# A change to a kernel

A Trainium2 kernel in raw Bass. Each change is traced through the code before it is run; then its result is given, and at the end why.

## The kernel

This version passes the check below. Parts that the changes do not touch are left out, as marked.

~~~python
from contextlib import ExitStack
import concourse.bass as bass
from concourse import mybir
F32 = mybir.dt.float32
BF16 = mybir.dt.bfloat16
I32 = mybir.dt.int32
ALU = mybir.AluOpType
ACT = mybir.ActivationFunctionType
AX = mybir.AxisListType.X
P = 128
EPS = 1e-5
NEG = -1e30
BAD_ROW = 1 << 20
class Chain:
    def __init__(self, eng, sem):
        self.eng, self.sem, self.n = eng, sem, 0
    def after(self, ins):
        ins.then_inc(self.sem, 1)
        self.n += 1
    def sync(self):
        self.eng.wait_ge(self.sem, self.n)
    def link(self, ins):
        self.after(ins)
        self.sync()
    def restart(self):
        self.sync()
        self.eng.sem_clear(self.sem)
        self.n = 0
def build(nc, d, out, sorted0, sorted1, ydram):
    B, S, C = d["L0_attn_x"].shape
    E = d["L0_ffn_router_w"].shape[0]
    F = d["L1_ffn_w1"].shape[2]
    NK = d["L0_attn_Wk"].shape[0]
    LAT = d["L1_attn_wgq"].shape[1]
    H, LH, HD, W, NL = 16, 8, 8, 32, 64
    T = S // P
    NT = B * T
    FC = F // P
    ROW = C + 2
    NT0 = sorted0.shape[0] // P
    NT1 = sorted1.shape[0] // P
    NT1U = NT1 - 1
    NB = S // W
    G = 4
# ... lines 45 to 49 left out
    y_v = ydram.rearrange("(k n p) c -> p k n c", p=P, k=2)
    ctx = ExitStack()
    with ctx:
        def sb(name, shape, dt=F32):
            return ctx.enter_context(nc.sbuf_tensor(name, shape, dt))
        def sem(name):
            return ctx.enter_context(nc.semaphore(name))
        x_all = sb("x_all", [P, NT, C])
        xr_all = sb("xr_all", [P, NT, ROW])
        xnT_all = sb("xnT_all", [C, B * (W + S)])
        w2 = sb("w2", [P, E * FC, C])
        b1T = sb("b1T", [P, E * FC])
        b2_bc = sb("b2_bc", [P, E, C])
# ... lines 63 to 66 left out
        ident = sb("ident", [P, P])
# ... lines 68 to 114 left out
        gate = sb("gate", [P, 2, NT])
# ... lines 116 to 125 left out
        expert = sb("expert", [P, 2, NT1], I32)
# ... lines 127 to 132 left out
        SPACE = 20620
        arena = sb("arena", [P, SPACE + E * F])
        w1 = arena[:, SPACE:SPACE + E * F].rearrange("p (e f) -> p e f", e=E)
        at, limit = [0], [SPACE]
        def start_views(n=0):
            at[0] = n
        def view(n, parts=P, dt=F32):
            a = arena[0:parts, at[0]:at[0] + n]
            at[0] += n
            assert at[0] <= limit[0], at[0]
            return a if dt == F32 else a.bitcast(dt)
        psum = ctx.enter_context(nc.psum_tensor("psum", [P, 8, 512], F32))
# ... lines 145 to 151 left out
        s_chain = sem("s_chain")
# ... lines 153 to 158 left out
        s_phase = sem("s_phase")
# ... lines 160 to 166 left out
        s_rt = sem("s_rt")
        s_rex = sem("s_rex")
        s_rps = sem("s_rps")
        s_slot = sem("s_slot")
        s_sc = sem("s_sc")
# ... lines 172 to 177 stand in the diff
            eng.drain().then_inc(s_phase, 1)
            eng.wait_ge(s_phase, 3 * n)
        def xnT(b, lo=0, hi=S):
            return xnT_all[:, b * (W + S) + W + lo:b * (W + S) + W + hi]
# ... lines 182 to 190 left out
        def load_list(eng, sem_, pairs):
            for dst, src in pairs:
                eng.dma_start(dst, src).then_inc(sem_, 16)
        def x_loads(sp):
            for b in range(B):
                sp.dma_start(x_all[:, b * T:(b + 1) * T, :], x_v[:, b * T:(b + 1) * T, :]).then_inc(s_x[b], 16)
# ... lines 197 to 214 left out
        def late_loads(sp):
            def prefill(dst, sem_):
                v = dst.rearrange("(n p) c -> p n c", p=P)
                sp.dma_start(v, pre_row.unsqueeze(1).to_broadcast([P, dst.shape[0] // P, ROW])).then_inc(sem_, 16)
# ... lines 219 to 389 left out
        def norm_dve(v, layer):
            def statistics(i):
                ch = Chain(v, s_chain)
                tiles = [i * 2 * T + t for t in range(2 * T)]
                if layer:
                    for t, n in enumerate(tiles):
                        if t % T == 0:
                            v.wait_ge(s_yl[t // T], 16 * (i + 1))
                        xt = flat(x_all, n)
# ... lines 399 to 415 left out
                v.tensor_scalar(rs, rs, 1.0 / C, EPS, ALU.mult, ALU.add).then_inc(s_stat, 1)
                ch.restart()
            def rows(i):
                ch = Chain(v, s_chain)
                m, rs = (a[:, i * 2 * T:(i + 1) * 2 * T] for a in (mean, rstd))
                v.wait_ge(s_root, NP2 * layer + i + 1)
# ... lines 422 to 424 left out
                for b in (2 * i, 2 * i + 1):
                    for t in range(T):
                        n = b * T + t
                        ins = v.tensor_scalar(xr_all[:, n, 0:C], flat(x_all, n), rstd[:, n:n + 1], mean[:, n:n + 1],
                                              ALU.mult, ALU.add)
                    ins.then_inc(s_xn, 1)
# ... lines 431 to 440 left out
            v.wait_ge(s_lg, B * (layer + 1))
# ... lines 442 to 447 left out
        def norm_pe(pe, layer):
            def stage(pe, prev, cur):
# ... lines 450 to 458 left out
                if prev:
                    b = batch(prev)
                    pe.wait_ge(s_xT, b + (B * layer + 1))
# ... lines 462 to 466 left out
        def norm_act(act, layer):
            def root(i):
                rs = rstd[:, i * 2 * T:(i + 1) * 2 * T]
                act.wait_ge(s_stat, i + (NP2 * layer + 1))
                act.activation(rs, rs, ACT.Sqrt).then_inc(s_root, 1)
            def channels(i):
                for b in (2 * i, 2 * i + 1):
                    act.wait_ge(s_tp, B * layer + b + 1)
                    act.activation(xnT(b), psum[:, b % 2, :], ACT.Copy).then_inc(s_xT, 1)
            root(0)
            root(1)
# ... lines 478 to 486 stand in the diff
            ch = Chain(v, s_chain)
            nt = NT1 if layer else NT0
            v.wait_ge(s_lgu, layer + 1)
            ch.link(v.tensor_reduce(top[:, :], lg[:, :, :], AX, ALU.max))
            ch.after(v.tensor_tensor(ra[:, :, :], lg[:, :, :], bc_e(top[:, :]), ALU.subtract))
            ch.sync()
            v.engine_nop().then_inc(s_rt, 1)
# ... lines 494 to 509 left out
            v.engine_nop().then_inc(s_rt, 1)
            v.wait_ge(s_rex, layer + 1)
# ... lines 512 to 517 left out
            v.wait_ge(s_rps, layer + 1)
# ... lines 519 to 522 left out
            step = 1
# ... lines 524 to 531 left out
            v.engine_nop().then_inc(s_rt, 1)
# ... lines 533 to 538 left out
            step = 1
# ... lines 540 to 559 left out
        def routing_act(act, layer):
            act.wait_ge(s_rt, 3 * layer + 1)
            act.activation(ex[:, :, :], ra[:, :, :], ACT.Exp).then_inc(s_rex, 1)
        def routing_pe(pe, layer):
            pe.wait_ge(s_rt, 3 * layer + 2)
            m = mb[:, :, :].rearrange("p t e -> p (t e)")
            pe.matmul(psum[:, 6, 0:NT * E], lower[:, :], m, start=True, stop=True)
            pe.matmul(psum[:, 7, 0:NT * E], onesb[:, 0:P], m, start=True, stop=True).then_inc(s_rps, 1)
        def scatter_pool(g, layer, choice, dst):
# ... lines 569 to 574 stand in the diff
                elif t < 2 * B:
                    g.wait_ge(a_zqr, 2 + t // 2)
                g.indirect_dma_start(out=dst, out_offset=bass.IndirectOffsetOnAxis(ap=slot[:, choice, t:t + 1], axis=0),
                                     in_=xr_all[:, t, :], in_offset=None, bounds_check=dst.shape[0] - 1,
                                     oob_is_err=False).then_inc(s_sc, 16)
# ... lines 580 to 621 left out
        (g_xTp, g_xTr, g_yp, g_yr) = (sem(n) for n in "g_xTp g_xTr g_yp g_yr".split())
# ... lines 623 to 635 left out
        def group_load(sp, g):
# ... lines 637 to 643 left out
            for j in range(4):
                e = sp.value_load(expert[0:1, 0, 4 * g + j:4 * g + j + 1], min_val=0, max_val=E - 1)
                sp.dma_start(g_w[g % 2][:, j, :, :].rearrange("p a c -> p (a c)"),
                             mix0_e[:, bass.ds(e, 1), :, :].rearrange("p o a c -> p (o a c)")).then_inc(
# ... lines 648 to 690 left out
        def group_pool(g, n):
# ... lines 692 to 697 left out
            for j in range(4):
                g.indirect_dma_start(out=ydram, out_offset=bass.IndirectOffsetOnAxis(
                    ap=g_id[r][:, j:j + 1], axis=0), in_=g_y[r][:, j, :], in_offset=None,
                    bounds_check=ydram.shape[0] - 1, oob_is_err=False).then_inc(g_sc[r], 16)
# ... lines 702 to 826 left out
        def state_act(act, three, two, one, mid, behind):
# ... lines 828 to 832 left out
            if three:
                b, r = batch(three), three[0] % 2
                act.wait_ge(b_rl, b + 1)
                for t in range(T):
                    ins = act.activation(a_on[:, t, :], a_o[r][:, t, :], ACT.Identity, bias=a_nb[:, t:t + 1],
                                         scale=a_rl[:, t:t + 1])
# ... lines 839 to 847 left out
            if one:
                b, r = batch(one), one[0] % 2
                act.wait_ge(b_g, b + 1)
                act.activation(a_G.rearrange("p k c -> p (k c)"), psum[:, 0, 0:2 * NG],
                               ACT.Copy).then_inc(b_gs, 1)
# ... lines 853 to 857 left out
        def state_dve(v, three, two, one, mid, behind):
            ch = Chain(v, s_chain)
            if three:
                v.wait_ge(b_sq, batch(three) + 1)
                ch.link(v.reciprocal(a_rl[:, :], a_ve[:, :]))
                v.scalar_tensor_tensor(out=a_nb[:, :], in0=mv4[:, :, 0], scalar=-1.0, in1=a_rl[:, :], op0=ALU.mult,
                                       op1=ALU.mult).then_inc(b_rl, 1)
# ... lines 865 to 869 left out
            if two:
# ... lines 871 to 879 left out
                v.tensor_tensor(a_bd, a_s[:, 0, :], bmask[:, :, :].rearrange("p h e -> p (h e)"),
                                ALU.mult).then_inc(b_bd, 1)
# ... lines 882 to 884 left out
            if one:
                b, r = batch(one), one[0] % 2
                v.scalar_tensor_tensor(out=a_kh[r].rearrange("p t k (h e) -> p (t k h) e", e=HD),
                                       in0=a_uk[:, bass.ds(b * 2 * S, 2 * S)].rearrange("p (n e) -> p n e", e=HD),
                                       scalar=1.0, in1=a_kn[:, :].unsqueeze(2).to_broadcast([P, NKN, HD]),
                                       op0=ALU.add, op1=ALU.mult).then_inc(b_kh, 1)
# ... lines 891 to 913 left out
        def state_pool(g, three, two, one, mid, behind):
            if three:
# ... lines 916 to 918 left out
                xb = x_all[:, bass.ds(b * T, T), :]
                g.tensor_tensor(xb, xb, a_w.rearrange("p (t c) -> p t c", t=T), ALU.add).then_inc(b_xu, 1)
# ... lines 921 to 923 left out
        def states(eng, stage):
# ... lines 925 to 928 left out
            for k in range(B + 2):
                mid, behind = None, None
                if k > FIRST and nxt <= NGR:
                    mid, nxt = nxt, nxt + 1
                if (k - FIRST) % 2 == (1 if k > FIRST else 0) and k >= FIRST and nxt < NGR:
# ... lines 934 to 1062 stand in the diff
            for b in range(B):
                if b >= 2:
                    sp.wait_ge(s_yu, b - 1)
                sp.dma_start(yl[b % 2], y_v[:, 0, b * T:(b + 1) * T, :]).then_inc(s_yl[b % 2], 16)
        start_views()
        W2 = 2 * W
        XP = W + S
        HE = G * (HD + 1)
        c_kz = [view(G * XP).rearrange("p (h n) -> p h n", h=G) for _ in range(2)]
        c_gq = [view(S) for _ in range(2)]
# ... lines 1073 to 1085 stand in the diff
        c_t = [view(T * 2 * H).rearrange("p (a n) -> p a n", a=2) for _ in range(2)]
        c_mx = view(H)
        c_lmx = view(LH)
        c_rs = view(2 * H)
        c_lrs = view(2 * LH)
        c_v = [view((NB + 1) * G * HE).rearrange("p (n g h e) -> p n g h e", n=NB + 1, g=G, h=G) for _ in range(2)]
        c_q = [mix0[:, k * S:(k + 1) * S] for k in range(2)]
# ... lines 1093 to 1095 left out
        first = ["Q", "K", "V", "G", "GX", "GQ"]
        even = ["L0", "L1", "T0", "T1", "-remT", "LT0", "LT1", "-remo", "O0", "+Q", "+K"]
        odd = ["L2", "L3", "T2", "T3", "-cbT", "LT2", "LT3", "O1", "-out", "+V", "+G", "+GX", "+GQ"]
        def ring_uses():
            seq = [(n, 0) for n in first]
            for b in range(B):
                for n in even + odd:
                    owner = b + (n[0] == "+") - (n[0] == "-")
                    if 0 <= owner < B:
# ... lines 1105 to 1110 stand in the diff
        (c_init, c_xpr, c_sr, c_sxr, c_pr, c_lpr, c_cbr) = (
            sem(n) for n in "c_init c_xpr c_sr c_sxr c_pr c_lpr c_cbr".split())
        def slot_of(name, b):
            k = uses_of[name, b]
            return psum[:, 4 + k % 4, :], r_rdy[k % 4], r_free[k % 4], k // 4 + 1
        def filled(eng, name, b):
            o, rdy, free, n = slot_of(name, b)
            eng.wait_ge(rdy, n)
            return o, free
        def emptied(eng, name, b):
            _, _, free, n = slot_of(name, b)
            eng.wait_ge(free, n)
        def attn1_init(g):
            ch = Chain(g, s_pool)
            g.sem_clear(s_pool)
            g.wait_ge(s_phase, 3)
            for r in range(2):
                g.wait_ge(g_sc[r], 64 * (NGR // 2))
            step = S // NL
            for r in range(2):
# ... lines 1131 to 1141 left out
                ch.link(g.memset(c_v[r], 0.0))
                for h in range(G):
                    ch.link(g.memset(c_v[r][W * h:W * h + W, :, :, h, HD:HD + 1], 1.0))
# ... lines 1145 to 1151 stand in the diff
                    pe.wait_ge(free, n - 1)
                return o, rdy
            def project(name, b):
# ... lines 1155 to 1182 left out
            def scores(u):
# ... lines 1184 to 1249 left out
            def remote(name, b):
# ... lines 1251 to 1263 left out
                elif name == "cbT":
                    pe.wait_ge(c_cbr, b + 1)
                    o, rdy = begin(name, b)
                    for t in range(T):
                        mm = pe.transpose(o[:, t * P:(t + 1) * P], c_cb[:, t * C:(t + 1) * C], ident[:, :])
                else:
                    emptied(pe, "cbT", b)
                    o, rdy = begin(name, b)
                    for t in range(T):
# ... lines 1273 to 1286 stand in the diff
                transposes(b, 1)
                remote("remT", b - 1)
                scores(2 * b + 1)
                latent_transposes(b, 0)
                latent_transposes(b, 1)
                remote("remo", b - 1)
# ... lines 1293 to 1299 left out
                scores(2 * b + 2)
                remote("cbT", b - 1)
                latent_transposes(b, 2)
                latent_transposes(b, 3)
                values(b, 1)
# ... lines 1305 to 1313 stand in the diff
                    act.activation(c_q[b % 2], o, ACT.Copy).then_inc(free, 1)
            def keys(b):
                if b < B:
                    o, free = filled(act, "K", b)
                    for h in range(G):
                        ins = act.activation(c_kz[b % 2][:, h, W:XP], o, ACT.Copy, scale=head_m[:, h:h + 1])
                    ins.then_inc(free, 1)
            def window_values(b):
                if b < B:
                    o, free = filled(act, "V", b)
                    for h in range(G):
                        row = slice(W * h, W * h + W)
                        ins = act.activation(c_v[b % 2][row, 1:NB + 1, :, h, 0:HD],
                                             o[row, :].rearrange("p (n g e) -> p n g e", n=NB, g=G), ACT.Copy)
                    ins.then_inc(free, 1)
            def gates(b):
                if b < B:
                    o, free = filled(act, "G", b)
                    act.activation(c_t[b % 2].rearrange("p a n -> p (a n)"), o[:, 0:T * 2 * H], ACT.Tanh,
                                   scale=0.5).then_inc(free, 1)
            def pooled_rows(b):
                if b < B:
                    act.wait_ge(c_xpr, 2 * b + 1)
                    act.activation(c_xp8.rearrange("p (n h) -> p n h", h=LH),
                                   c_xp.unsqueeze(2).to_broadcast([C, NL, LH]), ACT.Copy).then_inc(c_xpr, 1)
            def latent_queries(b):
                if b < B:
                    o, free = filled(act, "GQ", b)
                    act.activation(c_gq[b % 2][0:LAT, :], o[0:LAT, :], ACT.Copy).then_inc(free, 1)
            def probs(b, t):
                if b >= B:
                    return
                j = b * T + t
                act.wait_ge(c_sxr, j + 1)
                if j >= 2:
                    filled(act, f"T{(t - 2) % T}", b - (t < 2))
                act.activation(c_p[t % 2], c_sx[t % 2], ACT.Exp).then_inc(c_pr, 1)
            def latent_probs(b, t):
                emptied(act, f"L{t}", b)
# ... lines 1353 to 1358 stand in the diff
            def remote(name, b):
                if b >= 0:
# ... lines 1361 to 1376 stand in the diff
                latent_turned(b, 0)
                latent_turned(b, 1)
                probs(b, 2)
                probs(b, 3)
                queries(b + 1)
                keys(b + 1)
                pooled_rows(b + 1)
                latent_probs(b, 2)
                latent_probs(b, 3)
                remote("cbT", b - 1)
                latent_turned(b, 2)
                latent_turned(b, 3)
                probs(b + 1, 0)
                probs(b + 1, 1)
# ... lines 1391 to 1399 stand in the diff
                    v.tensor_reduce(c_xp, xnT(b).rearrange("p (n e) -> p n e", n=NL), AX, ALU.add).then_inc(c_xpr, 1)
            def latent_operands(b):
                if b < B:
                    o, free = filled(v, "GX", b)
                    v.tensor_tensor(c_gk[b % 2][0:LAT, :, :],
                                    o[0:LAT, G * LAT:G * LAT + NL].unsqueeze(2).to_broadcast([LAT, NL, LH]),
                                    gk_m[:, 0:LH].unsqueeze(1).to_broadcast([LAT, NL, LH]), ALU.mult)
                    v.tensor_tensor(c_gv[b % 2][:, :, :, 0:HD],
                                    o[:, 0:G * LAT].rearrange("p (j h e) -> p j h e", j=G, h=LH),
                                    gm[:, :].unsqueeze(1).unsqueeze(3).to_broadcast([P, G, LH, HD]),
                                    ALU.mult).then_inc(free, 1)
            def window_softmax(u):
                if u >= 2 * B:
                    return
                v.wait_ge(c_sr, u + 1)
                for tt in range(2):
                    j = 2 * u + tt
                    sv = psum[:, 0:G, tt * 256:(tt + 1) * 256].rearrange("p g (h c m) -> p g h c m", h=G, c=2)
                    cur = sv[:, :, :, 1, :]
                    ch.link(v.copy_predicated(cur, later[:, :].bitcast(I32).unsqueeze(1).unsqueeze(1)
                                              .to_broadcast([P, G, G, W]), sv[:, :, :, 0, :]))
                    mx = c_mx.rearrange("p (g h) -> p g h", g=G)
                    ch.link(v.tensor_reduce(mx, cur, AX, ALU.max))
                    if j >= 2:
                        v.wait_ge(c_pr, j - 1)
                    v.tensor_tensor(c_sx[tt].rearrange("p (g h m) -> p g h m", g=G, h=G), cur,
                                    mx.unsqueeze(3).to_broadcast([P, G, G, W]), ALU.subtract).then_inc(c_sxr, 1)
                    v.wait_ge(c_sxr, j + 1)
            def latent_softmax(b, t):
                o, free = filled(v, f"L{t}", b)
                n = (t + 1) * 16
                sv = o[:, 0:n * LH].rearrange("p (n h) -> p n h", h=LH)
# ... lines 1432 to 1435 left out
                v.tensor_tensor(c_lsx[t % 2][:, 0:n * LH].rearrange("p (n h) -> p n h", h=LH), sv,
                                c_lmx.unsqueeze(1).to_broadcast([P, n, LH]), ALU.subtract).then_inc(free, 1)
                v.wait_ge(free, slot_of(f"L{t}", b)[3])
            def split(b, t):
                o, free = filled(v, f"T{t}", b)
                ov = o.rearrange("p (g q) -> p g q", g=G)
                for part, m in ((c_pp, m_prev), (c_pc, m_cur)):
                    ins = v.tensor_tensor(part[t % 2].rearrange("p (g q) -> p g q", g=G), ov,
                                          m[:, :, :].rearrange("p k q -> p (k q)").unsqueeze(1).to_broadcast([P, G, P]),
                                          ALU.mult)
                ins.then_inc(free, 1)
            def normalise(b, s):
                o, free = filled(v, f"O{s}", b)
# ... lines 1449 to 1458 left out
                v.tensor_tensor(c_rem[:, 2 * s * LAT:2 * (s + 1) * LAT].rearrange("p (n e) -> p n e", e=HD),
                                lv[:, :, 0:HD], c_lrs.unsqueeze(2).to_broadcast([P, 2 * LH, HD]),
                                ALU.mult).then_inc(free, 1)
                v.wait_ge(free, slot_of(f"O{s}", b)[3])
            def joined(b):
                if b < 0:
                    return
                o, free = filled(v, "remo", b)
                v.scalar_tensor_tensor(out=c_cb.rearrange("p (n e) -> p n e", e=HD),
                                       in0=c_t[b % 2][:, 1, :].unsqueeze(2).to_broadcast([P, T * H, HD]), scalar=1.0,
                                       in1=o.rearrange("p (n e) -> p n e", e=HD), op0=ALU.add,
                                       op1=ALU.mult).then_inc(free, 1)
                v.wait_ge(free, slot_of("remo", b)[3])
                v.tensor_tensor(c_cb, c_cb, c_lg, ALU.add).then_inc(c_cbr, 1)
            def onto_stream(b):
# ... lines 1474 to 1486 stand in the diff
                split(b, 1)
                joined(b - 1)
                window_softmax(2 * b + 1)
                normalise(b, 0)
                pooled(b + 1)
                latent_softmax(b, 2)
                latent_softmax(b, 3)
                split(b, 2)
                split(b, 3)
                window_softmax(2 * b + 2)
# ... lines 1497 to 1559 stand in the diff
            x_loads(sp)
            late_loads(sp)
            group_loads(sp)
            sp.wait_ge(s_phase, 3)
            sp.wait_ge(b_xu, 1 + B)
            y0_loads(sp)
            sp.dma_start(w1, d["L1_ffn_w1"].rearrange("e h f -> h e f")).then_inc(s_w3, 16)
            sp.wait_ge(s_phase, 9)
# ... lines 1568 to 1572 left out
        def _(g):
# ... lines 1574 to 1577 left out
            attn1_init(g)
            scatter_pool(g, 1, 0, sorted1)
# ... lines 1580 to 1585 stand in the diff
            norm_act(act, 0)
            routing_act(act, 0)
# ... lines 1588 to 1590 left out
            phase_end(act, 1)
            norm_act(act, 1)
# ... lines 1593 to 1602 stand in the diff
                         (a_nsu, 2), (a_nsq, 1), (a_red, 1), (b_w, 1), (b_xu, 1), (g_yr, 1)]:
                v.sem_inc(s, n)
            norm_dve(v, 0)
            routing_dve(v, 0)
# ... lines 1607 to 1610 left out
            phase_end(v, 1)
            v.wait_ge(s_sc, 16 * NT)
            v.wait_ge(b_xu, 1 + B)
# ... lines 1614 to 1624 stand in the diff
            pe.wait_ge(s_seta, 1)
            norm_pe(pe, 0)
# ... lines 1627 to 1630 left out
            routing_pe(pe, 0)
# ... lines 1632 to 1636 left out
            phase_end(pe, 1)
            pe.wait_ge(s_stat, NP2 + 1)
            unused_products(pe, 28)
            norm_pe(pe, 1)
            phase_end(pe, 2)
# ... lines 1642 to 1651 stand in the diff
        "L1_attn_wgk", "L1_attn_wgv", "L1_attn_r_out_w", "L1_attn_gate_local_w", "L1_attn_gate_remote_w",
        "L1_attn_w_out", "L1_ffn_gate_w", "L1_ffn_w1", "L1_ffn_b1", "L1_ffn_w2", "L1_ffn_b2"]
def kernel(**inputs):
# ... lines 1655 to 1663 left out
    shape = inputs["L0_attn_x"].shape
# ... lines 1665 to 1668 left out
    sorted1 = nc.dram_tensor("sorted1", (2 * rows + experts * P, shape[2] + 2), F32, kind="Internal").ap()
    ydram = nc.dram_tensor("ydram", (2 * rows, shape[2]), F32, kind="Internal").ap()
# ... lines 1671 to 1673 left out
~~~

## The check

Each version is built for the chip and then run in the instruction-level simulator with its race detector on. The run must end, and the outputs must be finite and agree with the reference within bounds. A version can fail by a data race, a semaphore race, a deadlock, NaN or inf, wrong values, a read of memory that it has not written, or a refusal by the build. The simulator fills memory that was never written with NaN and refuses most reads of bytes that still belong to an earlier tile.

## Change 1, to the kernel above

~~~diff
--- before.py
+++ after.py
@@ -172,6 +172,7 @@
         s_out = sem("s_out")
         s_alone = sem("s_alone")
         s_l1 = sem("s_l1")
+        s_ids = sem("s_ids")
         def alone(eng):
             eng.sem_inc(s_alone, 1)
         def phase_end(eng, n):
@@ -478,9 +479,9 @@
             if not layer:
                 setup_act(act)
             for i in range(NP2):
+                channels(i)
                 if i + 2 < NP2:
                     root(i + 2)
-                channels(i)
         def bc_e(a):
             return a.unsqueeze(2).to_broadcast([P, NT, E])
         def routing_dve(v, layer):
@@ -569,6 +570,9 @@
             g.wait_ge(s_slot, layer + 1)
             g.wait_ge(s_xn, B * (layer + 1))
             g.wait_ge(s_pre[layer], 16)
+            if layer and not choice:
+                g.tensor_copy(xr_all[:, :, C:C + 1], gate[:, 0, :].unsqueeze(2)).then_inc(s_ids, 1)
+                g.wait_ge(s_ids, 1)
             for t in range(NT):
                 if layer:
                     g.wait_ge(c_sxr, (choice * NT + t) // 3 + 1)
@@ -934,129 +938,6 @@
                     behind, nxt = nxt, nxt + 1
                 stage(eng, one_of(k - 2), one_of(k - 1), one_of(k), mid, behind)
             assert nxt == NGR + 1
-        start_views()
-        RING = 8
-        FX = 4
-        f_xb = [view(FX * ROW).rearrange("p (j c) -> p j c", j=FX) for _ in range(RING // FX)]
-        f_x = [f_xb[r // FX][:, r % FX, :] for r in range(RING)]
-        f_y = [view(C) for _ in range(RING)]
-        f_xT = [view(P) for _ in range(2)]
-        f_w1 = [view(F) for _ in range(4)]
-        f_hT = [view(F) for _ in range(4)]
-        f_id = [sb(f"f_id{r}", [P, 1], I32) for r in range(RING)]
-        f_xTp, f_xTr, f_hp, f_hTr, f_yp, f_yr, f_idr = (
-            sem(n) for n in "f_xTp f_xTr f_hp f_hTr f_yp f_yr f_idr".split())
-        f_ld = [sem(f"f_ld{h}") for h in range(RING // FX)]
-        f_sc = [sem(f"f_sc{r}") for r in range(RING)]
-        f_w = [sem(f"f_w{r}") for r in range(4)]
-        def steps(lead, lag, step):
-            for k in range(-lead, NT1 + lag):
-                step(k)
-        def tile(k, off):
-            n = k + off
-            return (n, n // RING, n % RING) if 0 <= n < NT1U else None
-        def rows_here(eng, rr, u):
-            eng.wait_ge(f_ld[rr // FX], (u + 1) * 16)
-        def expert_of(eng, k):
-            return eng.value_load(expert[0:1, 1, bass.ds(k, 1)], min_val=0, max_val=E - 1)
-        def ffn_sp(sp):
-            sv = sorted1.rearrange("(n p) c -> p n c", p=P)
-            def step(k):
-                t = tile(k, -2)
-                if t:
-                    n, u, rr = t
-                    e = expert_of(sp, n)
-                    if n >= 4:
-                        sp.wait_ge(f_hp, n - 3)
-                    sp.dma_start(f_w1[rr % 4], w1[:, bass.ds(e, 1), :].rearrange("p a f -> p (a f)")).then_inc(
-                        f_w[rr % 4], 16)
-                if k % FX == 0 and k < NT1:
-                    h = k // FX % 2
-                    if k >= RING:
-                        sp.wait_ge(f_xTp, k - FX)
-                        sp.wait_ge(f_idr, k - FX)
-                    sp.dma_start(f_xb[h], sv[:, k:k + FX, :]).then_inc(f_ld[h], 16)
-            steps(0, 2, step)
-        def ffn_pe(pe):
-            def step(k):
-                t = tile(k, 1)
-                if t:
-                    n, u, rr = t
-                    rows_here(pe, rr, u)
-                    pe.transpose(psum[:, rr % 2, 0:P], f_x[rr][:, 0:C], ident[:, :]).then_inc(f_xTp, 1)
-                t = tile(k, 0)
-                if t:
-                    n, u, rr = t
-                    pe.wait_ge(f_xTr, n + 1)
-                    pe.wait_ge(f_w[rr % 4], (u * 2 + (rr // 4 + 1)) * 16)
-                    for j in range(FC):
-                        mm = pe.matmul(psum[:, 2 + rr % 2, j * P:(j + 1) * P], f_w1[rr % 4][:, j * P:(j + 1) * P],
-                                       f_xT[rr % 2], start=True, stop=True)
-                    mm.then_inc(f_hp, 1)
-                t = tile(k, -2)
-                if t:
-                    n, u, rr = t
-                    e = expert_of(pe, n)
-                    pe.wait_ge(f_hTr, n + 1)
-                    if n >= 2:
-                        pe.wait_ge(f_yr, n - 1)
-                    for j in range(FC):
-                        mm = pe.matmul(psum[:, 6 + rr % 2, 0:C], f_hT[rr % 4][:, j * P:(j + 1) * P],
-                                       w2[:, bass.ds(e * FC + j, 1), :].rearrange("p a f -> p (a f)"),
-                                       start=(j == 0), stop=(j == FC - 1))
-                    mm.then_inc(f_yp, 1)
-            steps(1, 2, step)
-        def ffn_act(act):
-            def step(k):
-                t = tile(k, 1)
-                if t:
-                    n, u, rr = t
-                    act.wait_ge(f_xTp, n + 1)
-                    act.activation(f_xT[rr % 2], psum[:, rr % 2, 0:P], ACT.Copy).then_inc(f_xTr, 1)
-                t = tile(k, 0)
-                if t:
-                    n, u, rr = t
-                    e = expert_of(act, n)
-                    act.wait_ge(f_hp, n + 1)
-                    for j in range(FC):
-                        ins = act.activation(f_hT[rr % 4][:, j * P:(j + 1) * P],
-                                             psum[:, 2 + rr % 2, j * P:(j + 1) * P], ACT.Relu,
-                                             bias=b1T[:, bass.ds(e * FC + j, 1)])
-                    ins.then_inc(f_hTr, 1)
-            steps(1, 0, step)
-        def ffn_dve(v):
-            def step(k):
-                t = tile(k, 1)
-                if t:
-                    n, u, rr = t
-                    rows_here(v, rr, u)
-                    if u:
-                        v.wait_ge(f_sc[rr], u * 16)
-                    v.tensor_copy(f_id[rr][:, :], f_x[rr][:, C + 1:C + 2].bitcast(I32)).then_inc(f_idr, 1)
-                t = tile(k, -2)
-                if t:
-                    n, u, rr = t
-                    e = expert_of(v, n)
-                    v.wait_ge(f_yp, n + 1)
-                    if u:
-                        v.wait_ge(f_sc[rr], u * 16)
-                    v.tensor_tensor(f_y[rr], psum[:, 6 + rr % 2, 0:C],
-                                    b2_bc[:, bass.ds(e, 1), :].rearrange("p a f -> p (a f)"),
-                                    ALU.add).then_inc(f_yr, 1)
-            steps(1, 2, step)
-        def ffn_pool(g):
-            def step(k):
-                t = tile(k, 0)
-                if t:
-                    n, u, rr = t
-                    g.wait_ge(f_idr, n + 1)
-                    alone(g)
-                    g.wait_ge(f_yr, n + 1)
-                    alone(g)
-                    g.indirect_dma_start(out=ydram, out_offset=bass.IndirectOffsetOnAxis(
-                        ap=f_id[rr][:, :], axis=0), in_=f_y[rr], in_offset=None,
-                        bounds_check=ydram.shape[0] - 1, oob_is_err=False).then_inc(f_sc[rr], 16)
-            steps(0, 0, step)
         def y0_loads(sp):
             for r in range(2):
                 sp.wait_ge(g_sc[r], 64 * (NGR // 2))
@@ -1073,13 +954,15 @@
         c_gk = [view(LH * NL).rearrange("p (n h) -> p n h", h=LH) for _ in range(2)]
         c_gv = [view(G * LH * (HD + 1)).rearrange("p (j h e) -> p j h e", j=G, h=LH) for _ in range(2)]
         c_lg = view(S)
+        c_p = [view(512) for _ in range(2)]
+        between = at[0]
         c_lsx = [view(512) for _ in range(2)]
         c_sx = [view(512) for _ in range(2)]
-        c_p = [view(512) for _ in range(2)]
         c_pp = [view(512) for _ in range(2)]
         c_pc = [view(512) for _ in range(2)]
         c_lp = [view(512) for _ in range(2)]
         c_lpT = [view(512) for _ in range(2)]
+        between_end = at[0]
         c_rem = view(T * LAT)
         c_rT = view(T * LAT)
         c_xp = view(NL)
@@ -1105,6 +988,8 @@
                         seq.append((n.lstrip("+-"), owner))
             seq += [(n, B - 1) for n in ("remT", "remo", "cbT", "out")]
             return {use: k for k, use in enumerate(seq)}
+        M1 = 5
+        z_add = [sem(f"z_add{b}") for b in range(B)]
         uses_of = ring_uses()
         r_rdy = [sem(f"r_rdy{n}") for n in range(4)]
         r_free = [sem(f"r_free{n}") for n in range(4)]
@@ -1145,7 +1030,7 @@
                 ch.link(g.tensor_copy(c_gv[r][:, :, :, HD:HD + 1],
                                       gm[:, :].unsqueeze(1).unsqueeze(3).to_broadcast([P, G, LH, 1])))
             g.engine_nop().then_inc(c_init, 1)
-        def attn1_pe(pe):
+        def attn1_pe(pe, lo, hi):
             def begin(name, b):
                 o, rdy, free, n = slot_of(name, b)
                 if n > 1:
@@ -1273,14 +1158,15 @@
                         mm = pe.matmul(o[:, t * C:(t + 1) * C], c_cbT[:, t * P:(t + 1) * P], wout[:, :], start=True,
                                        stop=True)
                 mm.then_inc(rdy, 1)
-            for name in first:
-                project(name, 0)
-            emptied(pe, "V", 0)
-            emptied(pe, "G", 0)
-            routing_pe(pe, 1)
-            scores(0)
-            pe.wait_ge(s_rt, 6)
-            for b in range(B):
+            if lo == 0:
+                for name in first:
+                    project(name, 0)
+                emptied(pe, "V", 0)
+                emptied(pe, "G", 0)
+                routing_pe(pe, 1)
+                scores(0)
+                pe.wait_ge(s_rt, 6)
+            for b in range(lo, hi):
                 latent_scores(b, 0)
                 latent_scores(b, 1)
                 transposes(b, 0)
@@ -1305,9 +1191,10 @@
                 remote("out", b - 1)
                 for name in ("V", "G", "GX", "GQ"):
                     project(name, b + 1)
-            for name in ("remT", "remo", "cbT", "out"):
-                remote(name, B - 1)
-        def attn1_act(act):
+            if hi == B:
+                for name in ("remT", "remo", "cbT", "out"):
+                    remote(name, B - 1)
+        def attn1_act(act, lo, hi):
             def queries(b):
                 if b < B:
                     o, free = filled(act, "Q", b)
@@ -1353,6 +1240,8 @@
                 n = (t + 1) * P
                 act.activation(c_lp[t % 2][:, 0:n], c_lsx[t % 2][:, 0:n], ACT.Exp).then_inc(c_lpr, 1)
             def latent_turned(b, t):
+                if b == M1 and t == 0:
+                    rows_out(act)
                 o, free = filled(act, f"LT{t}", b)
                 n = (t + 1) * P
                 act.activation(c_lpT[t % 2][:, 0:n], o[:, 0:n], ACT.Copy).then_inc(free, 1)
@@ -1361,16 +1250,17 @@
                     o, free = filled(act, name, b)
                     dst = c_rT if name == "remT" else c_cbT
                     act.activation(dst, o[:, 0:T * LAT if name == "remT" else S], ACT.Copy).then_inc(free, 1)
-            queries(0)
-            keys(0)
-            window_values(0)
-            pooled_rows(0)
-            routing_act(act, 1)
-            gates(0)
-            latent_queries(0)
-            probs(0, 0)
-            probs(0, 1)
-            for b in range(B):
+            if lo == 0:
+                queries(0)
+                keys(0)
+                window_values(0)
+                pooled_rows(0)
+                routing_act(act, 1)
+                gates(0)
+                latent_queries(0)
+                probs(0, 0)
+                probs(0, 1)
+            for b in range(lo, hi):
                 latent_probs(b, 0)
                 latent_probs(b, 1)
                 remote("remT", b - 1)
@@ -1391,9 +1281,10 @@
                 window_values(b + 1)
                 gates(b + 1)
                 latent_queries(b + 1)
-            remote("remT", B - 1)
-            remote("cbT", B - 1)
-        def attn1_dve(v):
+            if hi == B:
+                remote("remT", B - 1)
+                remote("cbT", B - 1)
+        def attn1_dve(v, lo, hi):
             ch = Chain(v, s_chain)
             def pooled(b):
                 if b < B:
@@ -1474,13 +1365,16 @@
                 if b < 0:
                     return
                 o, free = filled(v, "out", b)
+                if b >= M1:
+                    v.wait_ge(z_add[b], 32)
                 xb = x_all[:, b * T:(b + 1) * T, :]
                 v.tensor_tensor(xb, xb, o.rearrange("p (t c) -> p t c", t=T), ALU.add).then_inc(free, 1)
-            pooled(0)
-            routing_dve(v, 1)
-            latent_operands(0)
-            window_softmax(0)
-            for b in range(B):
+            if lo == 0:
+                pooled(0)
+                routing_dve(v, 1)
+                latent_operands(0)
+                window_softmax(0)
+            for b in range(lo, hi):
                 latent_softmax(b, 0)
                 latent_softmax(b, 1)
                 split(b, 0)
@@ -1497,63 +1391,166 @@
                 normalise(b, 1)
                 onto_stream(b - 1)
                 latent_operands(b + 1)
-            joined(B - 1)
-            onto_stream(B - 1)
+            if hi == B:
+                joined(B - 1)
+                onto_stream(B - 1)
             ch.restart()
-        s_ids = sem("s_ids")
+        start_views(between)
+        RING = 8
+        FX = 4
+        f_xb = [view(FX * ROW).rearrange("p (j c) -> p j c", j=FX) for _ in range(RING // FX)]
+        f_x = [f_xb[r // FX][:, r % FX, :] for r in range(RING)]
+        f_xT = [view(P) for _ in range(2)]
+        f_w1 = [view(F) for _ in range(4)]
+        f_hT = [view(F) for _ in range(3)]
+        assert at[0] <= between_end - RING * C
+        start_views(between_end - RING * C)
+        f_y = [view(C) for _ in range(RING)]
+        f_id = [sb(f"f_id{r}", [P, 2], I32) for r in range(RING)]
+        f_xTp, f_xTr, f_hp, f_hTr, f_yp, f_yr, f_idr, f_yb = (
+            sem(n) for n in "f_xTp f_xTr f_hp f_hTr f_yp f_yr f_idr f_yb".split())
+        f_ld = [sem(f"f_ld{h}") for h in range(RING // FX)]
+        f_sc = [sem(f"f_sc{r}") for r in range(RING)]
+        f_w = [sem(f"f_w{r}") for r in range(4)]
+        def steps(lead, lag, step):
+            for k in range(-lead, NT1 + lag):
+                step(k)
+        def tile(k, off):
+            n = k + off
+            return (n, n // RING, n % RING) if 0 <= n < NT1U else None
+        def rows_here(eng, rr, u):
+            eng.wait_ge(f_ld[rr // FX], (u + 1) * 16)
+        def expert_of(eng, k):
+            return eng.value_load(expert[0:1, 1, bass.ds(k, 1)], min_val=0, max_val=E - 1)
+        def rows_out(eng):
+            for r in range(RING):
+                eng.wait_ge(f_sc[r], 16 * ((NT1U - r - 1) // RING + 1))
+        def ffn_sp(sp):
+            sv = sorted1.rearrange("(n p) c -> p n c", p=P)
+            def step(k):
+                t = tile(k, -2)
+                if t:
+                    n, u, rr = t
+                    e = expert_of(sp, n)
+                    if n >= 4:
+                        sp.wait_ge(f_hp, n - 3)
+                    sp.dma_start(f_w1[rr % 4], w1[:, bass.ds(e, 1), :].rearrange("p a f -> p (a f)")).then_inc(
+                        f_w[rr % 4], 16)
+                if k % FX == 0 and k < NT1:
+                    h = k // FX % 2
+                    if k >= RING:
+                        sp.wait_ge(f_xTp, k - FX)
+                        sp.wait_ge(f_idr, k - FX)
+                    sp.dma_start(f_xb[h], sv[:, k:k + FX, :]).then_inc(f_ld[h], 16)
+            steps(0, 2, step)
+        def ffn_pe(pe):
+            def step(k):
+                t = tile(k, 1)
+                if t:
+                    n, u, rr = t
+                    rows_here(pe, rr, u)
+                    pe.transpose(psum[:, rr % 2, 0:P], f_x[rr][:, 0:C], ident[:, :]).then_inc(f_xTp, 1)
+                t = tile(k, 0)
+                if t:
+                    n, u, rr = t
+                    pe.wait_ge(f_xTr, n + 1)
+                    pe.wait_ge(f_w[rr % 4], (u * 2 + (rr // 4 + 1)) * 16)
+                    for j in range(FC):
+                        mm = pe.matmul(psum[:, 2 + rr % 2, j * P:(j + 1) * P], f_w1[rr % 4][:, j * P:(j + 1) * P],
+                                       f_xT[rr % 2], start=True, stop=True)
+                    mm.then_inc(f_hp, 1)
+                t = tile(k, -2)
+                if t:
+                    n, u, rr = t
+                    e = expert_of(pe, n)
+                    pe.wait_ge(f_hTr, n + 1)
+                    if n >= 2:
+                        pe.wait_ge(f_yr, n - 1)
+                    for j in range(FC):
+                        mm = pe.matmul(psum[:, 6 + rr % 2, 0:C], f_hT[n % 3][:, j * P:(j + 1) * P],
+                                       w2[:, bass.ds(e * FC + j, 1), :].rearrange("p a f -> p (a f)"),
+                                       start=(j == 0), stop=(j == FC - 1))
+                    mm.then_inc(f_yp, 1)
+            steps(1, 2, step)
+        def ffn_act(act):
+            def step(k):
+                t = tile(k, 1)
+                if t:
+                    n, u, rr = t
+                    act.wait_ge(f_xTp, n + 1)
+                    act.activation(f_xT[rr % 2], psum[:, rr % 2, 0:P], ACT.Copy).then_inc(f_xTr, 1)
+                t = tile(k, 0)
+                if t:
+                    n, u, rr = t
+                    e = expert_of(act, n)
+                    act.wait_ge(f_hp, n + 1)
+                    for j in range(FC):
+                        ins = act.activation(f_hT[n % 3][:, j * P:(j + 1) * P],
+                                             psum[:, 2 + rr % 2, j * P:(j + 1) * P], ACT.Relu,
+                                             bias=b1T[:, bass.ds(e * FC + j, 1)])
+                    ins.then_inc(f_hTr, 1)
+            steps(1, 0, step)
+        def ffn_dve(v):
+            def step(k):
+                t = tile(k, 1)
+                if t:
+                    n, u, rr = t
+                    rows_here(v, rr, u)
+                    if u:
+                        v.wait_ge(f_sc[rr], u * 16)
+                    v.tensor_copy(f_id[rr][:, :], f_x[rr][:, C:C + 2].bitcast(I32)).then_inc(f_idr, 1)
+                t = tile(k, -2)
+                if t:
+                    n, u, rr = t
+                    e = expert_of(v, n)
+                    v.wait_ge(f_yp, n + 1)
+                    if u:
+                        v.wait_ge(f_sc[rr], u * 16)
+                    v.tensor_tensor(f_y[rr], psum[:, 6 + rr % 2, 0:C],
+                                    b2_bc[:, bass.ds(e, 1), :].rearrange("p a f -> p (a f)"),
+                                    ALU.add).then_inc(f_yb, 1)
+                    v.wait_ge(f_yb, n + 1)
+                    v.tensor_scalar(f_y[rr], f_y[rr], f_id[rr][:, 0:1].bitcast(F32), None,
+                                    ALU.mult).then_inc(f_yr, 1)
+            steps(1, 2, step)
+        def ffn_pool(g):
+            def step(k):
+                t = tile(k, 0)
+                if t:
+                    n, u, rr = t
+                    g.wait_ge(f_idr, n + 1)
+                    alone(g)
+                    g.wait_ge(f_yr, n + 1)
+                    alone(g)
+                    g.indirect_dma_start(out=ydram, out_offset=bass.IndirectOffsetOnAxis(
+                        ap=f_id[rr][:, 1:2], axis=0), in_=f_y[rr], in_offset=None,
+                        bounds_check=ydram.shape[0] - 1, oob_is_err=False).then_inc(f_sc[rr], 16)
+            steps(0, 0, step)
         def ids1(g):
             g.wait_ge(s_sc, 16 * NT * 2)
             g.iota(xr_all[:, :, C + 1:C + 2].bitcast(I32), pattern=[[P, NT], [0, 1]], base=NT * P,
                    channel_multiplier=1).then_inc(s_ids, 1)
-            g.wait_ge(s_ids, 1)
-        start_views()
-        Z = 4
-        z_y = [view(2 * S).rearrange("p (k t c) -> p k t c", k=2, t=T) for _ in range(Z)]
-        z_ld = [sem(f"z_ld{r}") for r in range(Z)]
-        z_s = sem("z_s")
-        z_x = sem("z_x")
+            g.tensor_copy(xr_all[:, :, C:C + 1], gate[:, 1, :].unsqueeze(2)).then_inc(s_ids, 1)
+            g.wait_ge(s_ids, 3)
+        def last_pool(g):
+            rows_out(g)
+            for b in list(range(M1, B)) + list(range(M1)):
+                if b == M1 - 1:
+                    filled_free = slot_of("out", b)
+                    g.wait_ge(filled_free[2], filled_free[3])
+                for k in range(2):
+                    if k:
+                        g.wait_ge(z_add[b], 16)
+                    g.dma_start(x_all[:, b * T:(b + 1) * T, :], y_v[:, k, b * T:(b + 1) * T, :],
+                                accum_op=ALU.add).then_inc(z_add[b], 16)
         def last_sp(sp):
-            sp.wait_ge(s_phase, 9)
-            for r in range(RING):
-                sp.wait_ge(f_sc[r], 16 * ((NT1U - r - 1) // RING + 1))
-            def load(b):
-                for k in range(2):
-                    sp.dma_start(z_y[b % Z][:, k, :, :], y_v[:, k, b * T:(b + 1) * T, :]).then_inc(z_ld[b % Z], 16)
-            for b in range(Z):
-                load(b)
-            for b in range(B):
-                sp.wait_ge(z_x, b + 1)
-                if b + Z < B:
-                    load(b + Z)
+            for b in list(range(M1)) + list(range(M1, B)):
+                sp.wait_ge(z_add[b], 32)
+                if b >= M1:
+                    _, _, free, n = slot_of("out", b)
+                    sp.wait_ge(free, n)
                 sp.dma_start(out_v[:, b * T:(b + 1) * T, :], x_all[:, b * T:(b + 1) * T, :]).then_inc(s_out, 16)
             sp.wait_ge(s_out, 16 * B)
-        def last_act(act):
-            with act.Fori(0, B // Z) as i:
-                for r in range(Z):
-                    b = i * Z + r
-                    act.wait_ge(z_ld[r], (i + 1) * 32)
-                    for t in range(T):
-                        ins = act.activation(z_y[r][:, 0, t, :], z_y[r][:, 0, t, :], ACT.Copy,
-                                             scale=gate[:, 0, bass.ds(b * T + t, 1)])
-                    ins.then_inc(z_s, 1)
-        def last_dve(v):
-            ch = Chain(v, s_chain)
-            with v.Fori(0, B // Z) as i:
-                for r in range(Z):
-                    b = i * Z + r
-                    v.wait_ge(z_ld[r], (i + 1) * 32)
-                    for t in range(T):
-                        n = b * T + t
-                        xt = x_all[:, bass.ds(n, 1), :].rearrange("p a c -> p (a c)")
-                        ch.after(v.scalar_tensor_tensor(out=xt, in0=z_y[r][:, 1, t, :],
-                                                        scalar=gate[:, 1, bass.ds(n, 1)], in1=xt,
-                                                        op0=ALU.mult, op1=ALU.add))
-                    v.wait_ge(z_s, b + 1)
-                    alone(v)
-                    ch.sync()
-                    xb = x_all[:, bass.ds(b * T, T), :]
-                    v.tensor_tensor(xb, xb, z_y[r][:, 0, :, :], ALU.add).then_inc(z_x, 1)
-                    ch.restart()
         block = ctx.enter_context(nc.Block())
         @block.sync
         def _(sp):
@@ -1580,6 +1577,7 @@
             ids1(g)
             scatter_pool(g, 1, 1, sorted1)
             ffn_pool(g)
+            last_pool(g)
         @block.scalar
         def _(act):
             setup_loads(act)
@@ -1593,10 +1591,11 @@
             phase_end(act, 2)
             act.wait_ge(c_init, 1)
             act.wait_ge(s_l1, 1)
-            attn1_act(act)
+            attn1_act(act, 0, M1)
             phase_end(act, 3)
             ffn_act(act)
-            last_act(act)
+            phase_end(act, 4)
+            attn1_act(act, M1, B)
         @block.vector
         def _(v):
             for s, n in [(a_uqr, 2), (a_zqr, 2), (a_ukr, 2),
@@ -1614,11 +1613,12 @@
             norm_dve(v, 1)
             phase_end(v, 2)
             v.wait_ge(c_init, 1)
-            attn1_dve(v)
+            attn1_dve(v, 0, M1)
             phase_end(v, 3)
             v.wait_ge(s_w3, 48)
             ffn_dve(v)
-            last_dve(v)
+            phase_end(v, 4)
+            attn1_dve(v, M1, B)
         @block.tensor
         def _(pe):
             setup_pe(pe)
@@ -1642,10 +1642,12 @@
             pe.wait_ge(c_init, 1)
             pe.wait_ge(s_l1, 1)
             pe.wait_ge(s_lgu, 2)
-            attn1_pe(pe)
+            attn1_pe(pe, 0, M1)
             phase_end(pe, 3)
             pe.wait_ge(s_w3, 48)
             ffn_pe(pe)
+            phase_end(pe, 4)
+            attn1_pe(pe, M1, B)
 _INS = ["L0_attn_x", "L0_attn_Wq", "L0_attn_bq", "L0_attn_Wk", "L0_attn_bk", "L0_attn_Wv", "L0_attn_bv",
         "L0_attn_Wo", "L0_attn_bo", "L0_attn_ln_g", "L0_attn_ln_b", "L0_ffn_router_w", "L0_ffn_router_b",
         "L0_ffn_expert_w", "L0_ffn_expert_b", "L1_attn_wq", "L1_attn_wk", "L1_attn_wv", "L1_attn_wgq",
~~~

### Trace

1. Hunks in order.
- `s_ids` is declared earlier.
- `norm_act`: `channels(i)` now precedes `root(i + 2)`.
- `scatter_pool`: for layer 1, choice 0, Pool copies `gate[:, 0, :]` into column C of `xr_all`, with `s_ids` +1.
- The FFN block moves after attention.
- Arena: `c_p` moves ahead of `between`. The FFN views overlay the twelve 512-word views from `c_lsx` to `c_lpT`.
- New `M1 = 5` and `z_add[b]`. The `attn1_*` functions take `lo, hi`, and ACT gets `rows_out` before the first `c_lpT` write at b = 5.
- `onto_stream` waits `z_add[b]` at 32 for b >= 5.
- FFN: `f_hT` has three slots, `f_id` is [P, 2], and `f_y` is scaled by the gate, with `f_yb` between the two DVE operations.
- `ids1` also writes gate 1 to column C and waits for 3.
- The tail becomes accumulating DMAs in `last_pool` plus stores in `last_sp`. The engine bodies gain phase 4.

2. Sizes. `z_y[b % Z]` and `B // Z` in the old tail mean B is a multiple of 4. HD = 8 and H = 16 suggest C = 128, and S = 512 fits one bank, so T = 4. B = 8 gives NT = 32; this is inferred, because the shapes are not printed. F = 512 fills one bank.

3. Norm order. Does `channels(0)` before `root(2)` close a cycle? `channels(0)` waits `s_tp` for batches 0 and 1. Those need `rows(0)`, whose `s_root` wait is met by `root(0)`, already issued. `root(2)` is needed only by `rows(2)`. The DVE and PE loops are partly left out, but no printed wait makes batches 0 and 1 need root 2. No cycle is found.

4. Gate columns. `g.tensor_copy(xr_all[:, :, C:C + 1], ...)` is followed by `g.wait_ge(s_ids, 1)` before the first indirect DMA, so the read by DMA is ordered. Before the second write, `g.wait_ge(s_sc, 16 * NT * 2)` covers layer 0's NT scatters and the NT of choice 0. Iota and copy write different columns, and `wait_ge(s_ids, 3)` equals 1 + 2. Is `gate` ready at `s_slot`? The lines that write it and increment `s_slot` are left out, so nothing is concluded from them. The operands are SBUF fp32 with shape [P, NT, 1], legal for Pool.

5. Scatter pacing against the split. Pool's last wait is `c_sxr >= (32 + 31) // 3 + 1 = 22`. The first half of DVE ends with b = 4 and `window_softmax(10)`, so j = 20 and 21 and `c_sxr` = 22. Scatters therefore finish without needing the second half, which waits for the FFN. The equality is exact and there is no deadlock.

6. What crosses phase 3? In iteration 4, ACT runs `probs(5, 0)` and `probs(5, 1)`, filling `c_p`. That now lies before `between`, so it survives. `c_sx` for j = 20 and 21 is consumed by those calls. `c_lsx`, `c_lp`, `c_lpT`, `c_pp` and `c_pc` serve b = 4 only, within the iteration. `c_rem` lies after `between_end`; `c_lg`, `c_kz`, `c_gq`, `c_gk` and `c_gv` lie before `between`; `c_t` and `c_v` come later. `c_q` is in `mix0`. The overlay keeps the live data.

7. PSUM across the split. FFN uses banks 0 to 3, 6 and 7. Ring uses produced in iteration 4 are V, G, GX, GQ, Q and K of 5, the L, T, LT and O uses of 4, and the remote uses of 3. ACT and DVE consume each in the same iteration. Remote uses of 4 start in iteration 5. Banks 0 to 3 hold scores(10), already read. Phases 3 and 4 join PE, ACT and DVE. No bank conflict appears.

8. Arena layout. `f_xb` takes 2 * 4 * 130 = 1040 words, `f_xT` 256, `f_w1` 2048 and `f_hT` 1536: total 4880. The window is 12 * 512 = 6144, so the assert asks 4880 <= 5120 and holds. `f_y` spans 5120 to 6144, exactly the two `c_lpT` views.

9. Entry to phase 4. Are DMAs still touching the overlay? Each `f_w1` load is awaited by PE. For E = 8, NT1 = 72 and NT1U = 71. The last `f_xb` load starts at tile 68 and is awaited through tiles 68 to 70. Only scatters from `f_y` can remain. ACT runs `rows_out` before the first `latent_turned(5, 0)` write: r = 0 waits 16 * 9 and r = 7 waits 16 * 8, matching the tiles in each residue. PE reads `c_lpT` only afterwards. This closes.

10. Three `f_hT` slots. ACT writes slot n % 3 after `f_hp >= n + 1`. The old slot belongs to tile n - 3, whose PE read is issued at PE step n - 1. The `f_hp` increment for n comes at step n. The Trainium skill, on the TensorE page, says MATMULs complete in program order, so the read is finished.

11. DVE scaling. `f_id[rr]` is written at step n - 1 and read as a scalar at n + 2. Could it be stale? `v.wait_ge(f_yb, n + 1)` waits on a later DVE instruction of the strict FIFO engine, and this also orders `f_y`. At n = 8 the next `f_id[0]` write waits `f_sc[0] >= 16`, after the scatter and hence after `f_yr`.

12. Bits of the gate. The copy is int32 to int32. The Trainium skill's VectorE page says integer operands are converted and exact only below 2^24. A gate of 0.7 has bits 0x3F333333, about 1.06e9, so if this copy rounded them, the rounding could reach 32 units: a relative error near 3e-6. The id and `BAD_ROW` = 1048576 are exact. Such an error would be too small to fail by F. Padding rows carry out-of-bounds ids, so their gates reach no output.

13. Tail on Pool. `rows_out(g)` precedes reads of `ydram`. The DMA issues from GpSimd, the path that the Trainium skill requires for accumulation. The k = 1 add waits `z_add[b] >= 16`, so the two read-modify-writes do not overlap. For b = 5 to 7, DVE's addition waits 32. For 0 to 3, `onto_stream` ran before phase 3, and Pool passed `f_yr`, incremented by DVE after its phase 3 drain. For b = 4, Pool waits `out` free.

14. Deadlock in the tail? Pool adds 5, 6 and 7 first, needing nothing from half two. DVE reaches `onto_stream(4)` in iteration 5 with no `z_add` wait, so Pool then continues. `last_sp` waits 32 per batch, and for b >= 5 also `out` free. Ring slot waits keep each free count sequential, because `begin` waits n - 1. No cycle exists.

15. Chain and totals. `attn1_dve` restarts `s_chain` at each end, and the FFN does not use it. Semaphores removed: `z_ld` 4, `z_s`, `z_x`. Added: 8 `z_add` and `f_yb`, a net of 3; the total cannot be formed. `f_id` grows 4 bytes per slot.

16. Weighing. No certain fault was found. The residual risks are the unprinted gate write before `s_slot` and the unprinted semaphore and SBUF totals. The riskiest new access is `c_lpT` over `f_y` while scatters fly, closed by `if b == M1 and t == 0: rows_out(act)`. The accumulating DMA onto `x_all` is closed by `v.wait_ge(z_add[b], 32)` and the `out` free wait. The forecast is a pass.

Verdict before the run: it passes the check (chance of passing: 82 in 100).

### Result

The version passed the check.

## Why change 1 passed

A near version failed with a data race:

~~~text
RaceCondition: Single-core race (core 0)
WRITE(arena) without proper synchronization with prior op READ(arena) that updates f_sc7 to 128, but this WRITE only waited on f_sc7 >= 112. The prior op is SDMA packets on SWDGE queue 0 (qPoolDynamic) engines 0,1,2,3,4,5,6,7,8,9,10,11,12,13,14,15 (#199 on engine 0).
Prior Instruction I-3352 :  PL DMACopy out=[dt.float32@ydram_set:[[128, 8192], [1, 128]]] in=[dt.float32@arena_set+10448:[[24716, 128], [1, 128]], dt.int32@f_id7_set+1:[[2, 128], [1, 1]], R[Pool_val_8191_3350]] queue=qPoolDynamic mode=Copy oob_is_err=False cce_op=AluOpType.bypass single_packet=False ant_dge_precooked=False  update:S[f_sc7]+=16
[cut]
~~~

From that version to this one:

~~~diff
--- before.py
+++ after.py
@@ -1241,4 +1241,6 @@
                 act.activation(c_lp[t % 2][:, 0:n], c_lsx[t % 2][:, 0:n], ACT.Exp).then_inc(c_lpr, 1)
             def latent_turned(b, t):
+                if b == M1 and t == 0:
+                    rows_out(act)
                 o, free = filled(act, f"LT{t}", b)
                 n = (t + 1) * P
@@ -1399,9 +1401,10 @@
         f_xb = [view(FX * ROW).rearrange("p (j c) -> p j c", j=FX) for _ in range(RING // FX)]
         f_x = [f_xb[r // FX][:, r % FX, :] for r in range(RING)]
-        f_y = [view(C) for _ in range(RING)]
         f_xT = [view(P) for _ in range(2)]
         f_w1 = [view(F) for _ in range(4)]
         f_hT = [view(F) for _ in range(3)]
-        assert at[0] <= between_end
+        assert at[0] <= between_end - RING * C
+        start_views(between_end - RING * C)
+        f_y = [view(C) for _ in range(RING)]
         f_id = [sb(f"f_id{r}", [P, 2], I32) for r in range(RING)]
         f_xTp, f_xTr, f_hp, f_hTr, f_yp, f_yr, f_idr, f_yb = (
@@ -1420,4 +1423,7 @@
         def expert_of(eng, k):
             return eng.value_load(expert[0:1, 1, bass.ds(k, 1)], min_val=0, max_val=E - 1)
+        def rows_out(eng):
+            for r in range(RING):
+                eng.wait_ge(f_sc[r], 16 * ((NT1U - r - 1) // RING + 1))
         def ffn_sp(sp):
             sv = sorted1.rearrange("(n p) c -> p n c", p=P)
@@ -1528,6 +1534,5 @@
             g.wait_ge(s_ids, 3)
         def last_pool(g):
-            for r in range(RING):
-                g.wait_ge(f_sc[r], 16 * ((NT1U - r - 1) // RING + 1))
+            rows_out(g)
             for b in list(range(M1, B)) + list(range(M1)):
                 if b == M1 - 1:
~~~

The weak place is the arena overlay after phase 4. `phase_end` joins PE, ACT and DVE, but Pool's last indirect DMAs may still be reading `f_y`. A chip rule for DMA decides this: data is settled only once the full count of the completion semaphore has arrived. The Trainium skill states it, and the checker's message applies it.

In the near version `f_y` came right after `f_xb`. The message's `f_y[7]` at word 10448 puts `between` at 10448 - 1040 - 896 = 8512. Words 10448 to 10576 therefore cross the end of `c_sx[1]` and the first 16 words of `c_pp[0]`. DVE writes these in the second half. Its newest knowledge of slot 7 was `v.wait_ge(f_sc[rr], u * 16)` with u = 7, hence 112, while tile 63's scatter brings 128. The writer is not named; it is likely `split(5, 0)`.

Here `start_views(between_end - RING * C)` puts `f_y` exactly on the two `c_lpT` views, whose only writer is `latent_turned` on ACT. `if b == M1 and t == 0:` then `rows_out(act)` waits for 16 * 9 on slots 0 to 6 and 16 * 8 on slot 7 before the first such write. The other overlaid views hold only buffers whose readers finished before phase 4. A chip run is not run.

The trace in hindsight. The forecast was right. Step 9 decided it, on the layout found in step 8: `f_y` spans words 5120 to 6144 of the window, and `rows_out` asks 144 for r = 0 and 128 for r = 7. The message confirms the guessed sizes: 24716 - 20620 = 4096 = E * F, and `ydram` has 8192 rows of 128. Steps 3, 4 and 12 lean on left-out lines: the norm loops, the gate write before `s_slot`, and the ids of padding rows. The pass settles these doubts, and the semaphore and space totals of step 15, for the checker only. Whether the chip rounds the gate's bits in step 12 is not run.

To carry over. When buffers of one phase are laid over those of another, find every DMA that may still read them across the barrier, and check that the first engine to overwrite those bytes waits for the last full count, not for the count it saw one reuse earlier.
